# A change to a kernel

A Trainium2 kernel in Tile for eight cores. Each change is traced through the code before it is run; then its result is given, and at the end why.

## The inputs

From the reference program:

~~~python
kernel_name = 'mk_sandwich_d1_jaxref_r8_258cbe'
~~~

The reference program's inputs, by name, type and shape, before any split over the cores:

~~~text
L0_attn_x: bfloat16 [4, 1024, 256]
L0_attn_q_w: bfloat16 [256, 256]
L0_attn_k_w: bfloat16 [256, 256]
L0_attn_v_w: bfloat16 [256, 256]
L0_attn_q_b: bfloat16 [256]
L0_attn_k_b: bfloat16 [256]
L0_attn_v_b: bfloat16 [256]
L0_attn_out_w: bfloat16 [256, 256]
L0_attn_out_b: bfloat16 [256]
L0_ffn_ln1_w: bfloat16 [256]
L0_ffn_ln2_w: bfloat16 [256]
L0_ffn_Wq: bfloat16 [256, 256]
L0_ffn_Wk: bfloat16 [256, 256]
L0_ffn_Wv: bfloat16 [256, 256]
L0_ffn_Wo: bfloat16 [256, 256]
L0_ffn_A: bfloat16 [256, 16]
L0_ffn_B: bfloat16 [16, 1024]
L0_ffn_W_in_base: bfloat16 [1024, 256]
L0_ffn_W_up_base: bfloat16 [1024, 256]
L0_ffn_W_down: bfloat16 [256, 1024]
~~~

## The kernel

This version passes the check below. Parts that the changes do not touch are left out, as marked.

~~~python
import numpy as np
import concourse.tile as tile
import concourse.bass as bass
from concourse import mybir
from concourse.libnrt import PhysicalAddress, get_dma_mask_from_physical, logical_to_physical_core_id
F = mybir.ActivationFunctionType
A = mybir.AluOpType
X = mybir.AxisListType
f32, f16, bf16, i32 = mybir.dt.float32, mybir.dt.float16, mybir.dt.bfloat16, mybir.dt.int32
NEG = -1.0e30
MS = 64.0
GROUPS = [list(range(8))]
def input_shard_spec():
    return {"L0_attn_x": (("core_a", "core_b"), None, None)}
def _consts():
    perm = np.zeros((2, 128, 128), np.float16)
    mask = np.zeros((2, 64, 128), np.float32)
    for h in range(2):
        for i in range(64):
            perm[h, 64 * h + i, i] = 1
            perm[h, 64 * (1 - h) + i, 64 + i] = 1
        mask[h, :, :64] = np.where(np.arange(64)[None, :] <= np.arange(64)[:, None], 0.0, NEG)
        mask[h, :, 64:] = 0.0 if h == 1 else NEG
    mask = np.stack([np.tile(m.reshape(2, 32, 128).transpose(1, 0, 2), (4, 1, 1)) for m in mask])
# ... lines 25 to 52 left out
    rope = np.tile(cs, (4, 1)).reshape(128, 8, 2, 64)
    return perm, mask, sel, r1.reshape(128, 256), r2.reshape(128, 256), fold, shn, kc, np.ascontiguousarray(rope)
def kernel(tc, ins, outs):
    nc = tc.nc
    out = outs[0]
    I = {k: v for k, v in ins.items()}
    PE, ACT, DVE, POOL = nc.tensor, nc.scalar, nc.vector, nc.gpsimd
# ... lines 60 to 74 left out
    with ExitStack() as st:
        cp = st.enter_context(tc.sbuf_pool(name="cp", bufs=1))
        wp = st.enter_context(tc.sbuf_pool(name="wp", bufs=2))
        pp = st.enter_context(tc.sbuf_pool(name="pp", bufs=4))
# ... lines 79 to 82 left out
        def C(shape, dt, name, tag=None):
            return cp.tile(shape, dt, name=name, tag=tag or name)
        def BIG(dt=f32, n=1024):
            return big.tile([128, n], dt, name="bg", tag="bg")
        acc_t = acc.tile([128, 2, 256], f32, name="acc_t")
        turn = {"acc": 0}
        def ACC():
            turn["acc"] ^= 1
            return acc_t[:, turn["acc"], :]
        def MIS(dt=f32):
            return fil.tile([128, 512 if dt == f32 else 1024], dt, name="fl", tag="fl")
        def evac(o, i, eng=None):
            if eng == "act":
                nc.scalar.copy(out=o, in_=i)
            else:
                nc.vector.tensor_copy(out=o, in_=i)
# ... lines 99 to 114 left out
        ident = C([128, 128], f16, "ident"); nc.sync.dma_start(out=ident[:], in_=perm_d[0])
# ... lines 116 to 138 left out
        mask = C([128, 2, 128], bf16, "mask")
# ... lines 140 to 157 left out
        CH = ((0, 4), (4, 2), (6, 2))
# ... lines 159 to 161 left out
        def chunk_view(ts):
            return [t[:, 0:128 * n].rearrange("p (c s i) -> p c s i", c=2, i=64) for t, (_, n) in zip(ts, CH)]
# ... lines 164 to 169 left out
        def rsqrt(y, v):
            n = v.shape[-1]
            b = sp.tile([128, 4], f32, name="rs_b", tag="rs_b")[:, 0:n]
            nc.vector.tensor_scalar(y.bitcast(i32), v.bitcast(i32), -0.5, 1597463007.0, A.mult, A.add)
            for it in range(2):
                nc.vector.tensor_tensor(b, y, y, A.mult)
                nc.vector.scalar_tensor_tensor(b, b, -0.5, v, A.mult, A.mult)
                nc.vector.scalar_tensor_tensor(y, b, 1.5, y, A.add, A.mult)
        def stats(mv, src):
            s6 = sp.tile([128, 6], f32, name="s6", tag="s6")
            nc.vector.bn_stats(s6[:], src)
            nc.vector.bn_aggr(mv, s6[:])
        def wtrans(src, rmat, name, eng, ln=None):
            w = C([128, 2, 512], bf16 if ln is None else f16, name)
            for ic in range(2):
                ps = MIS()
                for oc in range(2):
                    nc.tensor.matmul(ps[:, oc * 256:oc * 256 + 256], src[:, oc, ic * 128:ic * 128 + 128], rmat[:],
                                     start=True, stop=True)
                if ln is None:
                    evac(w[:, ic, :], ps[:, 0:512], eng)
                else:
                    nc.vector.tensor_scalar(w[:, ic, :], ps[:, 0:512], lnwf[:, ln, ic:ic + 1], None, A.mult)
            return w
# ... lines 194 to 210 left out
        ps = MIS()
# ... lines 212 to 216 left out
        xnT = C([128, 2, 1024], f16, "xnT")
        mv = C([128, 8, 2], f32, "mv")
        rst = C([128, 8], f32, "rst")
        for half in range(2):
# ... lines 221 to 223 left out
            va = sp.tile([128, 4], f32, name="va", tag="va")
            nc.vector.tensor_scalar(va[:], mv[:, hs_, 1], 1e-5, None, A.add)
            rsqrt(rst[:, hs_], va[:])
            for s in range(4 * half, 4 * half + 4):
                xn = wp.tile([128, 256], f16, name="xn", tag="xn", bufs=4)
# ... lines 229 to 239 left out
        Q1 = C([128, 4, 512], f16, "Q1")
# ... lines 241 to 245 left out
        def rope_a(ps, bias, tab):
            t = wp.tile([128, 512], f16, name="rt", tag="rt", bufs=3)
            nc.vector.scalar_tensor_tensor(t[:], ps, bias, tab, A.add, A.mult)
            return t
        def rope_b(dst, t, shift, eng):
            if not shift:
                sq = wp.tile([128, 512], bf16, name="sq", tag="sq")
# ... lines 253 to 255 left out
            if shift:
                if eng == "act":
                    nc.scalar.activation(dst, p2, F.Identity, bias=kc[:, 0:1])
                else:
                    nc.vector.tensor_scalar(dst, p2, kc[:, 0:1], None, A.add)
            else:
                nc.tensor.matmul(p2, shn[:], sq[:], start=False, stop=True)
                if eng == "act":
                    nc.scalar.activation(dst, p2, F.Identity, bias=off[:, 0:1])
                else:
                    nc.vector.tensor_scalar(dst, p2, off[:, 0:1], None, A.add)
        def projk(g, half, eng=None):
            T_ = {}
            def a():
                ps = MIS()
                for c in range(2):
                    nc.tensor.matmul(ps[:, 0:512], wkT[:, c, g * 128:g * 128 + 128],
                                     xnT[:, c, half * 512:half * 512 + 512], start=c == 0, stop=c == 1)
                T_["t"] = rope_a(ps[:, 0:512], bcol[:, 1, g:g + 1],
                                 rope[:].rearrange("p s o i -> p (s o i)")[:, half * 512:half * 512 + 512])
            def b():
                rope_b(K1[:, g, half * 512:half * 512 + 512], T_["t"], True, eng)
            return a, b
        def projq(g, eng=None):
            T_ = {}
            def a():
                ps = MIS()
                for c in range(2):
                    nc.tensor.matmul(ps[:, 0:512], wqT[:, c, g * 128:g * 128 + 128], xq[:, c, :, 0, :],
                                     start=c == 0, stop=c == 1)
                T_["t"] = rope_a(ps[:, 0:512], bcol[:, 0, g:g + 1], ropeq[:])
            def b():
                rope_b(Q1[:, g, :], T_["t"], False, eng)
            return a, b
        ropeq = C([128, 512], f32, "ropeq")
        nc.gpsimd.tensor_copy(out=ropeq[:].rearrange("p (s i) -> p s i", s=8), in_=rope[:, :, 0, :])
        def vproj1(kp, eng=None):
            ps = MIS()
            for k2 in range(2):
                kt = kp * 2 + k2
                for c in range(2):
                    nc.tensor.matmul(ps[:, k2 * 256:k2 * 256 + 256], xnT[:, c, kt * 128:kt * 128 + 128],
                                     wvT[:, c, :], start=c == 0, stop=False)
                nc.tensor.matmul(ps[:, k2 * 256:k2 * 256 + 256], ones[0:1, :], brow[0:1, 0, :],
                                 start=False, stop=True)
            evac(V1[:, kp * 2:kp * 2 + 2, :, 0:16],
                 ps[:, 0:512].rearrange("p (k h d) -> p k h d", k=2, d=16), eng)
        oT1, oT2 = {}, {}
        def warm(bgs, n):
            for i in range(n):
                nc.tensor.matmul(bgs[i % 2][:, 0:512], ident[:], xnT[:, 0, 0:512], start=True, stop=True)
        def attn1_units(cq, g, old=None):
            s0, ns = CH[cq]
            nq = ns * 64
            kpu = 512 // nq
            st_ = {}
            def unit(j):
                pts = []
                def S():
                    if j == 0:
                        st_["ac"] = ACC()
                        if g == 0 and old is None:
                            oT1[cq] = C([128, 4, nq], f32, f"oT1_{cq}")
                    bgs = [BIG(), BIG()]
                    warm(bgs, 1)
                    for p, k in [(p, k) for p in range(2) for k in range(kpu)]:
                        kt = kpu * j + k
                        for r in (2 * p, 2 * p + 1):
                            nc.tensor.matmul(bgs[r // 2][:, (r % 2) * 512 + k * nq:(r % 2) * 512 + k * nq + nq],
                                             K1[32 * r:32 * r + 32, g, kt * 128:kt * 128 + 128],
                                             Q1[32 * r:32 * r + 32, g, s0 * 64:s0 * 64 + nq], start=True, stop=True)
                    for bg in bgs:
                        pt = pp.tile([128, 1024], f16, name="p1", tag="p1")
                        nc.scalar.activation(pt[:], bg[:], F.Exp, scale=0.25)
                        pts.append(pt)
                def PV():
                    ac = st_["ac"]
                    for k in range(kpu):
                        kt = kpu * j + k
                        for r in range(4):
                            nc.tensor.matmul(ac[32 * r:32 * r + 32, 0:nq],
                                             V1f[:, kt, 17 * (4 * g + r):17 * (4 * g + r) + 32],
                                             pts[r // 2][:, (r % 2) * 512 + k * nq:(r % 2) * 512 + k * nq + nq],
                                             start=kt == 0, stop=kt == 7)
                    if kt == 7:
                        evac(oT1[cq][:, g, :], ac[:, 0:nq])
                return S, PV
            return [unit(j) for j in range(8 // kpu)]
        def normed_a(oT, t2, flag=None):
            ps = MIS()
            for g in range(4):
                nc.tensor.transpose(ps[:, g * 128:g * 128 + 128], oT[:, g, t2 * 128:t2 * 128 + 128], id32[:])
            p4 = ps[:, 0:512].rearrange("p (h d) -> p h d", d=32)
            if flag is not None:
                c1 = sp.tile([128, 16], f32, name="c1", tag="c1")
                nc.vector.tensor_scalar(c1[:], p4[:, :, 16], 0.01, None, A.is_ge)
                nc.vector.scalar_tensor_tensor(flag, p4[:, :, 16], 60000.0, c1[:], A.is_le, A.mult)
            rc = sp.tile([128, 16], f32, name="rc", tag="rc")
            nc.vector.reciprocal(rc[:], p4[:, :, 16])
            on = wp.tile([128, 256], f16, name="on", tag="on")
            nc.vector.tensor_tensor(on[:].rearrange("p (h d) -> p h d", d=16), p4[:, :, 0:16],
                                    rc[:].unsqueeze(2).to_broadcast([128, 16, 16]), A.mult)
            return on
        def normed_b(on, name):
            p2 = MIS(f16)
            for c in range(2):
                nc.tensor.transpose(p2[:, c * 128:c * 128 + 128], on[:, c * 128:c * 128 + 128], ident[:])
            ot = wp.tile([128, 2, 128], f16, name=name, tag=name)
            evac(ot[:].rearrange("p c q -> p (c q)"), p2[:, 0:256])
            return ot
        x1 = C([128, 4, 256], f32, "x1")
        hsn = C([128, 4, 256], f32, "hsn")
        def post1(cq, check=True):
            t0, nt = CH[cq][0] // 2, CH[cq][1] // 2
            P = {}
            def a():
                P["on"] = [normed_a(oT1[cq], t2, flags[:, t0 + t2, :] if check else None) for t2 in range(nt)]
            def a2():
                P["ot"] = [normed_b(P["on"][t2], f"ot1{t2}") for t2 in range(nt)]
            def b():
                P["ps"] = MIS()
                P["mv"] = sp.tile([128, 2, 2], f32, name="m1", tag="m1")
                for t2 in range(nt):
                    ps = P["ps"][:, t2 * 256:t2 * 256 + 256]
                    for c in range(2):
                        nc.tensor.matmul(ps, P["ot"][t2][:, c, :], woT[:, c, :], start=c == 0, stop=False)
                    nc.tensor.matmul(ps, ones[0:1, :], brow[0:1, 1, :], start=False, stop=True)
                for t2 in range(nt):
                    stats(P["mv"][:, t2, :], P["ps"][:, t2 * 256:t2 * 256 + 256])
                v = sp.tile([128, 2], f32, name="v1", tag="v1")
                r = sp.tile([128, 2], f32, name="r1", tag="r1")
                nc.vector.tensor_scalar(v[:, 0:nt], P["mv"][:, 0:nt, 1], 1e-5, None, A.add)
                rsqrt(r[:, 0:nt], v[:, 0:nt])
                m2 = sp.tile([128, 2, 2], f32, name="m2", tag="m2")
                for t2 in range(nt):
                    y = wp.tile([128, 256], f32, name="y1", tag="y1")
                    nc.vector.tensor_scalar(y[:], P["ps"][:, t2 * 256:t2 * 256 + 256], P["mv"][:, t2, 0:1],
                                            r[:, t2:t2 + 1], A.subtract, A.mult)
                    nc.vector.tensor_tensor(x1[:, t0 + t2, :], y[:], xown[:, t0 + t2, :], A.add)
                    stats(m2[:, t2, :], x1[:, t0 + t2, :])
                w = sp.tile([128, 2, 2], f32, name="w2", tag="w2")
                q = sp.tile([128, 2, 2], f32, name="q2", tag="q2")
                nc.vector.tensor_scalar(w[:, 0, 0:nt], m2[:, 0:nt, 1], 1e-5, None, A.add)
                nc.vector.tensor_scalar(w[:, 1, 0:nt], m2[:, 0:nt, 1], 1.0 + 1e-6, 1e-11, A.mult, A.add)
                if nt == 1:
                    nc.vector.tensor_copy(out=w[:, :, 1], in_=w[:, :, 0])
                rsqrt(q[:].rearrange("p a t -> p (a t)"), w[:].rearrange("p a t -> p (a t)"))
                P["rr"] = []
                for t2 in range(nt):
                    rr = wp.tile([128, 256], f16, name="rr", tag="rr")
                    nc.vector.tensor_scalar(rr[:], x1[:, t0 + t2, :], m2[:, t2, 0:1], q[:, 1, t2:t2 + 1], A.subtract,
                                            A.mult)
                    P["rr"].append(rr)
                for t2 in range(nt):
                    nc.gpsimd.tensor_scalar(hsn[:, t0 + t2, :], x1[:, t0 + t2, :], m2[:, t2, 0:1], q[:, 0, t2:t2 + 1],
                                            A.subtract, A.mult)
            def c():
                p2 = MIS(f16)
                for t2 in range(nt):
                    for cc_ in range(2):
                        o = cc_ * nt * 128 + t2 * 128
                        nc.tensor.transpose(p2[:, o:o + 128], P["rr"][t2][:, cc_ * 128:cc_ * 128 + 128], ident[:])
                evac(aown_x[cq][:, 0:256 * nt], p2[:, 0:256 * nt])
            def d():
                cf = sp.tile([128, 1], f32, name="cf", tag="cf")
                nc.vector.tensor_reduce(cf[:], flags[:].rearrange("p t h -> p (t h)"), X.X, A.add)
                nc.vector.tensor_copy(out=aown_x[2][:, 256:257], in_=cf[:])
            return [a, a2, b, c] + ([d] if check and cq == 2 else [])
        def decide():
            ps = MIS()
            for k, t in enumerate((aown_x[2], aoth_x[2])):
                nc.tensor.matmul(ps[0:1, 0:1], t[:, 256:257], onec[:, 0:1], start=k == 0, stop=k == 1)
            nc.vector.tensor_copy(out=good[0:1, 0:1], in_=ps[0:1, 0:1])
        def redo(cq):
            s0, ns = CH[cq]
            for r in range(4):
                nc.sync.dma_start(out=Q1[32 * r + 16:32 * r + 17, :, s0 * 64:(s0 + ns) * 64],
                                  in_=zero[0:1, :, 0:ns * 64])
            for a in range(2):
                for s4 in range(ns):
                    for r in range(4):
                        for b in range(2):
                            max_piece(cq, a, s4, r, b, Q1, K1)
                max_apply(cq, a, Q1)
            for g in range(4):
                for S, PV in attn1_units(cq, g, oT1[cq]):
                    S()
                    PV()
            for f in post1(cq, False):
                f()
            swap(cq, 1)
        zero = C([1, 4, 256], f16, "zero"); nc.gpsimd.memset(zero[:], 0.0)
        onec = C([128, 1], f16, "onec"); nc.gpsimd.memset(onec[:], 1.0)
        K2 = C([128, 4, 8, 2, 64], f16, "K2")
        Q2 = C([128, 4, 512], f16, "Q2")
        Q2m = C([128, 4, 512], f16, "Q2m")
        Z = [C([128, 2, n, 128], f16, f"Z{c}") for c, (_, n) in enumerate(CH)]
        M = [C([128, 2, n, 4, 2], f32, f"M{c}") for c, (_, n) in enumerate(CH)]
        def proj2q(cq):
            s0, ns = CH[cq]
            nq = ns * 64
            gn = 512 // nq
            for gp in range(4 // gn):
                ps = MIS()
                for g2 in range(gn):
                    g = gn * gp + g2
                    for c in range(2):
                        nc.tensor.matmul(ps[:, g2 * nq:g2 * nq + nq], wq2T[:, c, g * 128:g * 128 + 128],
                                         aown[cq][:, c].rearrange("p s i -> p (s i)"), start=c == 0, stop=c == 1)
                evac(Q2[:, gn * gp:gn * gp + gn, s0 * 64:s0 * 64 + nq], ps[:].rearrange("p (g q) -> p g q", g=gn),
                     "act" if cq else None)
        def proj2k(cq, o, again=0):
            s0, ns = CH[cq]
            nq = ns * 64
            gn = 512 // nq
            src = (aown, (aoth, aoth2)[again])[o][cq]
            for gp in range(4 // gn):
                ps = MIS()
                for g2 in range(gn):
                    g = gn * gp + g2
                    for c in range(2):
                        nc.tensor.matmul(ps[:, g2 * nq:g2 * nq + nq], wk2T[:, c, g * 128:g * 128 + 128],
                                         src[:, c].rearrange("p s i -> p (s i)"), start=c == 0, stop=c == 1)
                k2o, k2i = K2[:, gn * gp:gn * gp + gn, s0:s0 + ns, o, :], ps[:].rearrange("p (g s i) -> p g s i", g=gn, i=64)
                if cq:
                    nc.scalar.activation(k2o, k2i, F.Identity, bias=kc[:, 0:1])
                else:
                    nc.vector.tensor_scalar(k2o, k2i, kc[:, 0:1], None, A.add)
        def proj2v(cq, again=0):
            s0, ns = CH[cq]
            for kp in range(0, ns, 2):
                ps = MIS()
                for k2 in range(2):
                    for o in range(2):
                        src = (aown, (aoth, aoth2)[again])[o][cq]
                        for c in range(2):
                            nc.tensor.matmul(ps[64 * o:64 * o + 64, k2 * 256:k2 * 256 + 256], src[:, c, kp + k2, :],
                                             wv2T[:, c, :], start=c == 0, stop=c == 1)
                evac(V2[:, s0 + kp:s0 + kp + 2, :, 0:16], ps[:].rearrange("p (k h d) -> p k h d", k=2, d=16),
                     "act" if cq else None)
        def max_piece(cq, a, s4, r, b, Q=None, K=None):
            s = CH[cq][0] + s4
            n = 512 if Q is not None else min((s + 1) * 128 - b * 512, 512)
            ps = MIS()
            diag = Q is None and s // 4 == b
            for half in range(2):
                g = 2 * a + half
                nc.tensor.matmul(ps[64 * half:64 * half + 64, 0:n],
                                 (Q2 if Q is None else Q)[32 * r:32 * r + 32, g, s * 64:s * 64 + 64],
                                 (K2[32 * r:32 * r + 32, g].rearrange("p s o i -> p (s o i)") if K is None else
                                  K[32 * r:32 * r + 32, g])[:, b * 512:b * 512 + n],
                                 start=True, stop=not diag)
                for q in range(2 if diag else 0):
                    nc.tensor.matmul(ps[64 * half:64 * half + 64, n - 128:n], sel[32 * r:32 * r + 32, q, :],
                                     mask[32 * r:32 * r + 32, q, :], start=False, stop=q == 1)
            nc.vector.tensor_reduce(M[cq][:, a, s4, r, b:b + 1], ps[:, 0:n], X.X, A.max)
        def max_apply(cq, a, Q=None):
            s0, ns = CH[cq]
            nq = ns * 64
            if s0 >= 4 or Q is not None:
                nc.vector.tensor_tensor(M[cq][:, a, :, :, 0], M[cq][:, a, :, :, 0], M[cq][:, a, :, :, 1], A.max)
            zz = Z[cq][:, a].rearrange("p s (r w) -> p s r w", w=32)
            nc.vector.tensor_scalar(M[cq][:, a, :, :, 0], M[cq][:, a, :, :, 0], 1.0 / MS, None, A.mult)
            nc.vector.tensor_copy(out=zz[:, :, :, 16], in_=M[cq][:, a, :, :, 0])
            nc.vector.tensor_tensor(zz[:, :, :, 17], M[cq][:, a, :, :, 0], zz[:, :, :, 16], A.subtract)
            for half in range(2):
                g = 2 * a + half
                ps = MIS()
                for s4 in range(ns):
                    nc.tensor.matmul(ps[:, s4 * 64:s4 * 64 + 64], Z[cq][64 * half:64 * half + 64, a, s4, :],
                                     ident[64 * half:64 * half + 64, 64 * half:64 * half + 64], start=True, stop=True)
                nc.vector.tensor_tensor((Q2m if Q is None else Q)[:, g, s0 * 64:s0 * 64 + nq], ps[:, 0:nq],
                                        (Q2 if Q is None else Q)[:, g, s0 * 64:s0 * 64 + nq], A.add)
        def maxes(cq, a):
            s0, ns = CH[cq]
            fs = [lambda s4=s4, r=r, b=b: max_piece(cq, a, s4, r, b)
                  for s4 in range(ns) for r in range(4) for b in range((s0 + s4) // 4 + 1)]
            return fs + [lambda: max_apply(cq, a)]
        UN = {0: [[0, 1, 3], [2]], 1: [[0, 1, 2, 3], [4, 5]], 2: [[0, 1, 2, 3], [4, 5, 6, 7]]}
        def attn2_units(cq, g):
            s0_, ns = CH[cq]
            last = s0_ + ns
            st_ = {}
            def unit(ui):
                kts = UN[cq][ui]
                offs, tot, pts = [], 0, []
                for kt in kts:
                    s0 = max(kt, s0_)
                    offs.append((kt, tot, s0, (last - s0) * 64))
                    tot += (last - s0) * 64
                def S():
                    if ui == 0:
                        st_["ac"] = ACC()
                        if g == 0 and cq not in oT2:
                            oT2[cq] = C([128, 4, ns * 64], f32, f"oT2_{cq}")
                    bgs = [BIG(), BIG()]
                    for p, (kt, o, s0, n) in [(p, f) for p in range(2) for f in offs]:
                        for r in (2 * p, 2 * p + 1):
                            nc.tensor.matmul(bgs[p][:, (r % 2) * 512 + o:(r % 2) * 512 + o + n],
                                             K2[32 * r:32 * r + 32, g, kt].rearrange("p o i -> p (o i)"),
                                             Q2m[32 * r:32 * r + 32, g, s0 * 64:s0 * 64 + n],
                                             start=True, stop=kt < s0_)
                        for b in range(2 if kt >= s0_ else 0):
                            for r in (2 * p, 2 * p + 1):
                                c0 = (r % 2) * 512 + o + 32 * b
                                nc.tensor.matmul(bgs[p][:, c0:c0 + 32], mask[32 * r:32 * r + 32, b, :],
                                                 sel[32 * r:32 * r + 32, 0, 0:32], start=False, stop=b == 1)
                    for bg in bgs:
                        pt = pp.tile([128, 2, 512], f16, name="p2", tag="p1")
                        nc.scalar.activation(pt[:, :, 0:tot], bg[:].rearrange("p (h c) -> p h c", h=2)[:, :, 0:tot],
                                             F.Exp, scale=0.25)
                        pts.append(pt)
                def PV():
                    ac = st_["ac"]
                    fin = ui == len(UN[cq]) - 1
                    for kt, o, s0, n in offs:
                        c0 = (s0 - s0_) * 64
                        for r in range(4):
                            nc.tensor.matmul(ac[32 * r:32 * r + 32, c0:c0 + n],
                                             V2f[:, kt, 17 * (4 * g + r):17 * (4 * g + r) + 32],
                                             pts[r // 2][:, r % 2, o:o + n], start=kt == 0,
                                             stop=fin and kt == kts[-1])
                    if fin:
                        evac(oT2[cq][:, g, :], ac[:, 0:ns * 64], "act")
                return S, PV
            return [unit(u) for u in range(len(UN[cq]))]
        def ffn(cq, S_=None):
            s0, ns = CH[cq]
            nq = ns * 64
            nt = nq // 128
            hT = aown[cq]
            S_ = {} if S_ is None else S_
            def hv(c):
                return hT[:, c].rearrange("p s i -> p (s i)")
            def pre():
                if "ha" not in S_:
                    S_["ha"] = wp.tile([16, 256], f32, name="ha", tag="ha")
                ps = MIS()
                for c in range(2):
                    nc.tensor.matmul(ps[0:16, 0:nq], am2[:, c, :], hv(c), start=c == 0, stop=c == 1)
                nc.vector.tensor_copy(out=S_["ha"][:, 0:nq], in_=ps[0:16, 0:nq])
            def mod_a():
                S_["on"] = [normed_a(oT2[cq], t2) for t2 in range(nt)]
            def mod_b():
                S_["ot"] = [normed_b(S_["on"][t2], f"ot2{t2}") for t2 in range(nt)]
            def mod():
                ots = S_["ot"]
                ps = MIS()
                for t2 in range(nt):
                    for c in range(2):
                        nc.tensor.matmul(ps[0:16, t2 * 128:t2 * 128 + 128], wa[:, c, :], ots[t2][:, c, :],
                                         start=c == 0, stop=c == 1)
                th = wp.tile([16, 256], f32, name="th", tag="th")
                nc.scalar.activation(th[:, 0:nq], ps[0:16, 0:nq], F.Tanh)
                S_["pr"] = wp.tile([16, 256], f16, name="pr", tag="pr")
                nc.vector.tensor_tensor(S_["pr"][:, 0:nq], th[:, 0:nq], S_["ha"][:, 0:nq], A.mult)
                if "aT" not in S_:
                    S_["aT"] = wp.tile([128, 8, nq], f16, name="aT", tag=f"aT{nq}", bufs=1)
            fn = 512 // nq
            def gate(fp):
                pk = [MIS(), MIS()]
                for k in range(2):
                    for f2 in range(fn):
                        f = fn * fp + f2
                        o = f2 * nq
                        ps = pk[k]
                        for c in range(2):
                            nc.tensor.matmul(ps[:, o:o + nq], wiT[:, k, c, f * 128:f * 128 + 128], hv(c),
                                             start=c == 0, stop=k == 1 and c == 1)
                        if k == 0:
                            nc.tensor.matmul(ps[:, o:o + nq], bm[:, f * 128:f * 128 + 128], S_["pr"][:, 0:nq],
                                             start=False, stop=True)
                tg = wp.tile([128, 512], f32, name="tg", tag="tg")
# ... lines 629 to 632 left out
            def down(t2):
# ... lines 634 to 638 left out
                y = wp.tile([128, 256], f32, name="y2", tag="y2")
                nc.vector.tensor_tensor(y[:], ps[:, 0:256], hsn[:, t, :], A.add)
                m3 = sp.tile([128, 2], f32, name="m3", tag="m3")
                stats(m3[:], y[:])
                r4_ = sp.tile([128, 1], f32, name="r4_", tag="r4_")
                v4_ = sp.tile([128, 1], f32, name="v4_", tag="v4_")
                nc.vector.tensor_scalar(v4_[:], m3[:, 1:2], 1e-5, None, A.add)
                rsqrt(r4_[:], v4_[:])
                nc.vector.tensor_scalar(y[:], y[:], m3[:, 0:1], r4_[:], A.subtract, A.mult)
                nc.vector.tensor_tensor(yout[t][:], y[:], x1[:, t, :], A.add)
                gather(t)
                store(t)
            return ([pre, mod_a, mod_b, mod] + [lambda fp=fp: gate(fp) for fp in range(8 // fn)] +
                    [lambda t2=t2: down(t2) for t2 in range(nt)] + [S_])
        for t in gat + aoth_x + aoth_r:
            nc.gpsimd.memset(t[:], 0.0)
        cc = st.enter_context(tc.collective(replica_groups=GROUPS,
                                            shared_outs=[t[:] for t in aoth_x + aoth_r] + [t[:] for t in gat], sems=10))
        def phys(arm, rank):
            lg = arm.logical - arm.logical % 8 + rank
            return logical_to_physical_core_id(lg, arm.node_id_4 & 1, trn_type="TRN2")
        def swap(cq, again=0):
            to, k = (aoth_x, aoth_r)[again][cq], (cq, 7 + cq)[again]
            for arm in tc.SwitchCoreId([mybir.EngineType.Pool], n=512):
                me = arm.logical % 8
                dst = phys(arm, me ^ 1)
                pa = PhysicalAddress.from_phys(dst)
                mask_ = get_dma_mask_from_physical(arm.pa.phys, dst)
                cc.remote_dma(to[:], aown_x[cq][:], remote_sem=cc.sems[k], pid=pa.pnc, routing_id=pa.rid,
                              dma_engine_mask=mask_)
                inc = bin(get_dma_mask_from_physical(dst, arm.pa.phys)).count("1")
                cc.wait_inc(cc.sems[k], inc, acquire=[to[:]])
        def gather(t):
            for arm in tc.SwitchCoreId([mybir.EngineType.Pool], n=512):
                me = arm.logical % 8
                dst = phys(arm, 0)
                pa = PhysicalAddress.from_phys(dst)
                cc.remote_dma(gat[t][:, me, :], yout[t][:], remote_sem=cc.sems[3 + t], pid=pa.pnc,
                              routing_id=pa.rid, dma_engine_mask=get_dma_mask_from_physical(arm.pa.phys, dst))
                if me == 0:
                    inc = sum(bin(get_dma_mask_from_physical(phys(arm, r), dst)).count("1") for r in range(8))
                    cc.wait_inc(cc.sems[3 + t], inc, acquire=[gat[t][:]])
        orr = out.rearrange("b (t s o i) d -> t s i b o d", s=2, o=2, i=64)
        def store(t):
            for s2 in range(2):
                for b in range(4):
                    nc.sync.dma_start(out=orr[t, s2, :, b, :, :], in_=gat[t][64 * s2:64 * s2 + 64, 2 * b:2 * b + 2, :])
        T = {}
        def weave(units, fillers, lead=0):
            n, m = len(units), len(fillers)
            done = 0
            for i, (S, PV) in enumerate(units):
                S()
                if pend:
                    pend.pop()()
                pend.append(PV)
                want = -(-m * (i + 1) // n)
                while done < want:
                    fillers[done]()
                    done += 1
        pend = []
        def flush():
            while pend:
                pend.pop()()
        def w_wo():
            nonlocal woT
            woT = wplain(wn["out"], "woT", None)
        def w_q2():
            nonlocal wq2T
            wq2T = wtrans(wn["Wq"], r2, "wq2T", None, 0)
        def w_k2():
            nonlocal wk2T
            wk2T = wtrans(wn["Wk"], r2, "wk2T", None, 0)
        def w_v2():
            nonlocal wv2T
            wv2T = wplain(wn["Wv"], "wv2T", None, 0)
        def w_a():
            nc.gpsimd.tensor_scalar(am2[:, 0, :], am[:, 0, :], lnwf[:, 1, 0:1], 0.1, A.mult, A.mult)
            nc.gpsimd.tensor_scalar(am2[:, 1, :], am[:, 1, :], lnwf[:, 1, 1:2], 0.1, A.mult, A.mult)
            ps = MIS()
            for c in range(2):
                for oc in range(2):
                    nc.tensor.matmul(ps[:, c * 16:c * 16 + 16], wn["Wo"][:, oc, c * 128:c * 128 + 128], am[:, oc, :],
                                     start=oc == 0, stop=oc == 1)
            evac(wa[:].rearrange("p a b -> p (a b)"), ps[:, 0:32])
        def w_in(k, c):
            ps = MIS(bf16)
            for f in range(8):
                nc.tensor.transpose(ps[:, f * 128:f * 128 + 128], win[:, k, f, c * 128:c * 128 + 128], identb[:])
            nc.vector.tensor_scalar(wiT[:, k, c, :], ps[:, 0:1024], lnwf[:, 1, c:c + 1], None, A.mult)
        def w_dn0():
            w_dn(0)
        def w_dn1():
            w_dn(1)
        def w_dn(c):
            ps = MIS(bf16)
            for f in range(8):
                nc.tensor.transpose(ps[:, f * 128:f * 128 + 128], wdn[:, c, f * 128:f * 128 + 128], identb[:])
            nc.vector.tensor_scalar(wdT[:, :, c * 128:c * 128 + 128], ps[:].rearrange("p (f q) -> p f q", f=8), 0.5, None,
                                    A.mult)
        woT = wq2T = wk2T = wv2T = None
        wa = C([128, 2, 16], f16, "wa")
# ... lines 741 to 750 left out
        def pj(g):
            (a0, b0), (a1, b1), (qa, qb) = projk(g, 0), projk(g, 1), projq(g)
            return [a0, a1, b0, qa, b1, qb]
        for z in Z:
            nc.gpsimd.memset(z[:], 0.0)
        A1 = [[u for g in range(4) for u in attn1_units(c, g)] for c in range(3)]
        A2 = [[u for g in range(4) for u in attn2_units(c, g)] for c in range(3)]
        def p2(cq, which):
            return {"q": [lambda: proj2q(cq)], "k0": [lambda: proj2k(cq, 0)], "k1": [lambda: proj2k(cq, 1)],
                    "v": [lambda: proj2v(cq)]}[which]
        order = st.enter_context(tc.manual_schedule(engines={mybir.EngineType.PE}))
        v = [lambda kp=kp: vproj1(kp) for kp in range(4)]
        j1 = pj(1)
        weave(A1[0][0:4], [v[0], j1[0], v[1], j1[1], j1[2], v[2], j1[3], j1[4], v[3], j1[5]])
        weave(A1[0][4:8], pj(2) + [w_wo])
        weave(A1[0][8:12], pj(3) + [w_q2, w_k2])
        weave(A1[0][12:16], [w_v2, w_a, lambda: w_in(0, 0)])
        P0, P1, P2 = post1(0), post1(1), post1(2)
        m0, m1, m2 = [maxes(c, 0) + maxes(c, 1) for c in range(3)]
        weave(A1[1], [w_dn0] + P0[0:2] + [w_dn1] + P0[2:3] + [lambda: w_in(0, 1), lambda: w_in(1, 0), lambda: w_in(1, 1)] +
              P0[3:4] + [lambda: swap(0)] + p2(0, "q") + p2(0, "k0"))
        weave(A1[2], P1[0:1] + p2(0, "k1") + P1[1:2] + p2(0, "v") + P1[2:3] + m0[0:12] + P1[3:4] + [lambda: swap(1)] +
              m0[12:] + p2(1, "q") + p2(1, "k0"))
        weave(A2[0], P2[0:1] + p2(1, "k1") + P2[1:2] + p2(1, "v") + P2[2:3] + m1[0:10] + P2[3:5] +
              [lambda: swap(2)] + m1[10:17] + p2(2, "q") + p2(2, "k0") + m1[17:])
        f0, f1, f2 = ffn(0), ffn(1), ffn(2)
        weave(A2[1], p2(2, "k1") + p2(2, "v") + f0[0:2] + m2[0:5] + f0[2:3] + m2[5:10] + f0[3:4] + m2[10:17] + [decide])
        weave(A2[2][0:4], m2[17:] + f0[4:8])
        flush()
        rv = nc.values_load(good[0:1, 0:1], min_val=0, max_val=16384)
        with tc.If(rv < 16384):
            for c in range(3):
                redo(c)
            for c in range(3):
                for f in p2(c, "q") + p2(c, "k0"):
                    f()
                proj2k(c, 1, 1)
                proj2v(c, 1)
                for f in maxes(c, 0) + maxes(c, 1):
                    f()
            for c in range(3):
                for g in range(4 if c < 2 else 2):
                    for S, PV in attn2_units(c, g):
                        S()
                        PV()
            for f in ffn(0, f0[-1])[0:8]:
                f()
        weave(A2[2][4:8], f1[0:2] + f0[8:9] + f1[2:3] + f0[9:10] + f1[3:7] + f2[0:1])
        flush()
        for f in f2[1:-1]:
            f()
~~~

## The check

Each version is built for the chip and then run in the instruction-level simulator with its race detector on. The run must end, and the outputs must be finite and agree with the reference within bounds. A version can fail by a data race, a semaphore race, a deadlock, NaN or inf, wrong values, a read of memory that it has not written, or a refusal by the build. The simulator fills memory that was never written with NaN and refuses most reads of bytes that still belong to an earlier tile. Tile gives a tile its slot at its first write; tiles of one tag take their slots in the order in which the code first writes them, while other ready work may be reordered; a deadlock over slots is found when the kernel is built.

## Change 1, to the kernel above

~~~diff
--- before.py
+++ after.py
@@ -301,9 +301,8 @@
             evac(V1[:, kp * 2:kp * 2 + 2, :, 0:16],
                  ps[:, 0:512].rearrange("p (k h d) -> p k h d", k=2, d=16), eng)
         oT1, oT2 = {}, {}
-        def warm(bgs, n):
-            for i in range(n):
-                nc.tensor.matmul(bgs[i % 2][:, 0:512], ident[:], xnT[:, 0, 0:512], start=True, stop=True)
+        def warm(bg):
+            nc.tensor.matmul(bg[:, 0:512], ident[:], xnT[:, 0, 0:512], start=True, stop=True)
         def attn1_units(cq, g, old=None):
             s0, ns = CH[cq]
             nq = ns * 64
@@ -311,23 +310,23 @@
             st_ = {}
             def unit(j):
                 pts = []
-                def S():
-                    if j == 0:
+                def S(p):
+                    if j == 0 and p == 0:
                         st_["ac"] = ACC()
                         if g == 0 and old is None:
                             oT1[cq] = C([128, 4, nq], f32, f"oT1_{cq}")
-                    bgs = [BIG(), BIG()]
-                    warm(bgs, 1)
-                    for p, k in [(p, k) for p in range(2) for k in range(kpu)]:
+                    bg = BIG()
+                    if p == 0:
+                        warm(bg)
+                    for k in range(kpu):
                         kt = kpu * j + k
                         for r in (2 * p, 2 * p + 1):
-                            nc.tensor.matmul(bgs[r // 2][:, (r % 2) * 512 + k * nq:(r % 2) * 512 + k * nq + nq],
+                            nc.tensor.matmul(bg[:, (r % 2) * 512 + k * nq:(r % 2) * 512 + k * nq + nq],
                                              K1[32 * r:32 * r + 32, g, kt * 128:kt * 128 + 128],
                                              Q1[32 * r:32 * r + 32, g, s0 * 64:s0 * 64 + nq], start=True, stop=True)
-                    for bg in bgs:
-                        pt = pp.tile([128, 1024], f16, name="p1", tag="p1")
-                        nc.scalar.activation(pt[:], bg[:], F.Exp, scale=0.25)
-                        pts.append(pt)
+                    pt = pp.tile([128, 1024], f16, name="p1", tag="p1")
+                    nc.scalar.activation(pt[:], bg[:], F.Exp, scale=0.25)
+                    pts.append(pt)
                 def PV():
                     ac = st_["ac"]
                     for k in range(kpu):
@@ -339,7 +338,7 @@
                                              start=kt == 0, stop=kt == 7)
                     if kt == 7:
                         evac(oT1[cq][:, g, :], ac[:, 0:nq])
-                return S, PV
+                return lambda: S(0), lambda: S(1), PV
             return [unit(j) for j in range(8 // kpu)]
         def normed_a(oT, t2, flag=None):
             ps = MIS()
@@ -436,11 +435,12 @@
                     for r in range(4):
                         for b in range(2):
                             max_piece(cq, a, s4, r, b, Q1, K1)
-                max_apply(cq, a, Q1)
+                max_apply_a(cq, a, Q1)
+                max_apply_b(cq, a, Q1)
             for g in range(4):
-                for S, PV in attn1_units(cq, g, oT1[cq]):
-                    S()
-                    PV()
+                for u in attn1_units(cq, g, oT1[cq]):
+                    for f in u:
+                        f()
             for f in post1(cq, False):
                 f()
             swap(cq, 1)
@@ -509,28 +509,33 @@
                     nc.tensor.matmul(ps[64 * half:64 * half + 64, n - 128:n], sel[32 * r:32 * r + 32, q, :],
                                      mask[32 * r:32 * r + 32, q, :], start=False, stop=q == 1)
             nc.vector.tensor_reduce(M[cq][:, a, s4, r, b:b + 1], ps[:, 0:n], X.X, A.max)
-        def max_apply(cq, a, Q=None):
+        def max_apply_a(cq, a, Q=None):
             s0, ns = CH[cq]
-            nq = ns * 64
             if s0 >= 4 or Q is not None:
                 nc.vector.tensor_tensor(M[cq][:, a, :, :, 0], M[cq][:, a, :, :, 0], M[cq][:, a, :, :, 1], A.max)
             zz = Z[cq][:, a].rearrange("p s (r w) -> p s r w", w=32)
-            nc.vector.tensor_scalar(M[cq][:, a, :, :, 0], M[cq][:, a, :, :, 0], 1.0 / MS, None, A.mult)
-            nc.vector.tensor_copy(out=zz[:, :, :, 16], in_=M[cq][:, a, :, :, 0])
-            nc.vector.tensor_tensor(zz[:, :, :, 17], M[cq][:, a, :, :, 0], zz[:, :, :, 16], A.subtract)
+            nc.vector.tensor_scalar(zz[:, :, :, 16], M[cq][:, a, :, :, 0], 1.0 / MS, None, A.mult)
+            nc.vector.scalar_tensor_tensor(zz[:, :, :, 17], M[cq][:, a, :, :, 0], 1.0 / MS, zz[:, :, :, 16], A.mult,
+                                           A.subtract)
+        def max_apply_b(cq, a, Q=None):
+            s0, ns = CH[cq]
+            nq = ns * 64
+            ps = MIS()
             for half in range(2):
-                g = 2 * a + half
-                ps = MIS()
                 for s4 in range(ns):
-                    nc.tensor.matmul(ps[:, s4 * 64:s4 * 64 + 64], Z[cq][64 * half:64 * half + 64, a, s4, :],
+                    nc.tensor.matmul(ps[:, half * nq + s4 * 64:half * nq + s4 * 64 + 64],
+                                     Z[cq][64 * half:64 * half + 64, a, s4, :],
                                      ident[64 * half:64 * half + 64, 64 * half:64 * half + 64], start=True, stop=True)
-                nc.vector.tensor_tensor((Q2m if Q is None else Q)[:, g, s0 * 64:s0 * 64 + nq], ps[:, 0:nq],
-                                        (Q2 if Q is None else Q)[:, g, s0 * 64:s0 * 64 + nq], A.add)
-        def maxes(cq, a):
+            nc.vector.tensor_tensor((Q2m if Q is None else Q)[:, 2 * a:2 * a + 2, s0 * 64:s0 * 64 + nq],
+                                    ps[:, 0:2 * nq].rearrange("p (g q) -> p g q", g=2),
+                                    (Q2 if Q is None else Q)[:, 2 * a:2 * a + 2, s0 * 64:s0 * 64 + nq], A.add)
+        def maxes(cq):
             s0, ns = CH[cq]
-            fs = [lambda s4=s4, r=r, b=b: max_piece(cq, a, s4, r, b)
-                  for s4 in range(ns) for r in range(4) for b in range((s0 + s4) // 4 + 1)]
-            return fs + [lambda: max_apply(cq, a)]
+            l0, l1 = [[lambda a=a, s4=s4, r=r, b=b: max_piece(cq, a, s4, r, b)
+                       for s4 in range(ns) for r in range(4) for b in range((s0 + s4) // 4 + 1)] for a in range(2)]
+            aa = [lambda a=a: max_apply_a(cq, a) for a in range(2)]
+            ab = [lambda a=a: max_apply_b(cq, a) for a in range(2)]
+            return l0 + aa[0:1] + l1[0:3] + ab[0:1] + l1[3:] + aa[1:], ab[1:]
         UN = {0: [[0, 1, 3], [2]], 1: [[0, 1, 2, 3], [4, 5]], 2: [[0, 1, 2, 3], [4, 5, 6, 7]]}
         def attn2_units(cq, g):
             s0_, ns = CH[cq]
@@ -543,28 +548,27 @@
                     s0 = max(kt, s0_)
                     offs.append((kt, tot, s0, (last - s0) * 64))
                     tot += (last - s0) * 64
-                def S():
-                    if ui == 0:
+                def S(p):
+                    if ui == 0 and p == 0:
                         st_["ac"] = ACC()
                         if g == 0 and cq not in oT2:
                             oT2[cq] = C([128, 4, ns * 64], f32, f"oT2_{cq}")
-                    bgs = [BIG(), BIG()]
-                    for p, (kt, o, s0, n) in [(p, f) for p in range(2) for f in offs]:
+                    bg = BIG()
+                    for kt, o, s0, n in offs:
                         for r in (2 * p, 2 * p + 1):
-                            nc.tensor.matmul(bgs[p][:, (r % 2) * 512 + o:(r % 2) * 512 + o + n],
+                            nc.tensor.matmul(bg[:, (r % 2) * 512 + o:(r % 2) * 512 + o + n],
                                              K2[32 * r:32 * r + 32, g, kt].rearrange("p o i -> p (o i)"),
                                              Q2m[32 * r:32 * r + 32, g, s0 * 64:s0 * 64 + n],
                                              start=True, stop=kt < s0_)
                         for b in range(2 if kt >= s0_ else 0):
                             for r in (2 * p, 2 * p + 1):
                                 c0 = (r % 2) * 512 + o + 32 * b
-                                nc.tensor.matmul(bgs[p][:, c0:c0 + 32], mask[32 * r:32 * r + 32, b, :],
+                                nc.tensor.matmul(bg[:, c0:c0 + 32], mask[32 * r:32 * r + 32, b, :],
                                                  sel[32 * r:32 * r + 32, 0, 0:32], start=False, stop=b == 1)
-                    for bg in bgs:
-                        pt = pp.tile([128, 2, 512], f16, name="p2", tag="p1")
-                        nc.scalar.activation(pt[:, :, 0:tot], bg[:].rearrange("p (h c) -> p h c", h=2)[:, :, 0:tot],
-                                             F.Exp, scale=0.25)
-                        pts.append(pt)
+                    pt = pp.tile([128, 2, 512], f16, name="p2", tag="p1")
+                    nc.scalar.activation(pt[:, :, 0:tot], bg[:].rearrange("p (h c) -> p h c", h=2)[:, :, 0:tot],
+                                         F.Exp, scale=0.25)
+                    pts.append(pt)
                 def PV():
                     ac = st_["ac"]
                     fin = ui == len(UN[cq]) - 1
@@ -577,7 +581,7 @@
                                              stop=fin and kt == kts[-1])
                     if fin:
                         evac(oT2[cq][:, g, :], ac[:, 0:ns * 64], "act")
-                return S, PV
+                return lambda: S(0), lambda: S(1), PV
             return [unit(u) for u in range(len(UN[cq]))]
         def ffn(cq, S_=None):
             s0, ns = CH[cq]
@@ -685,17 +689,20 @@
                     nc.sync.dma_start(out=orr[t, s2, :, b, :, :], in_=gat[t][64 * s2:64 * s2 + 64, 2 * b:2 * b + 2, :])
         T = {}
         def weave(units, fillers, lead=0):
-            n, m = len(units), len(fillers)
+            n, m = 3 * len(units) - 2, len(fillers)
             done = 0
-            for i, (S, PV) in enumerate(units):
-                S()
-                if pend:
-                    pend.pop()()
-                pend.append(PV)
-                want = -(-m * (i + 1) // n)
-                while done < want:
-                    fillers[done]()
-                    done += 1
+            for i, (S0, S1, PV) in enumerate(units):
+                for k in range(3):
+                    if k < 2:
+                        (S0, S1)[k]()
+                    else:
+                        if pend:
+                            pend.pop()()
+                        pend.append(PV)
+                    want = -(-m * (3 * i + k - 1) // n)
+                    while done < want:
+                        fillers[done]()
+                        done += 1
         pend = []
         def flush():
             while pend:
@@ -766,16 +773,16 @@
         weave(A1[0][8:12], pj(3) + [w_q2, w_k2])
         weave(A1[0][12:16], [w_v2, w_a, lambda: w_in(0, 0)])
         P0, P1, P2 = post1(0), post1(1), post1(2)
-        m0, m1, m2 = [maxes(c, 0) + maxes(c, 1) for c in range(3)]
+        (m0, e0), (m1, e1), (m2, e2) = [maxes(c) for c in range(3)]
         weave(A1[1], [w_dn0] + P0[0:2] + [w_dn1] + P0[2:3] + [lambda: w_in(0, 1), lambda: w_in(1, 0), lambda: w_in(1, 1)] +
               P0[3:4] + [lambda: swap(0)] + p2(0, "q") + p2(0, "k0"))
         weave(A1[2], P1[0:1] + p2(0, "k1") + P1[1:2] + p2(0, "v") + P1[2:3] + m0[0:12] + P1[3:4] + [lambda: swap(1)] +
-              m0[12:] + p2(1, "q") + p2(1, "k0"))
+              m0[12:] + p2(1, "q") + e0 + p2(1, "k0"))
         weave(A2[0], P2[0:1] + p2(1, "k1") + P2[1:2] + p2(1, "v") + P2[2:3] + m1[0:10] + P2[3:5] +
-              [lambda: swap(2)] + m1[10:17] + p2(2, "q") + p2(2, "k0") + m1[17:])
+              [lambda: swap(2)] + m1[10:17] + p2(2, "q") + m1[17:] + p2(2, "k0") + e1)
         f0, f1, f2 = ffn(0), ffn(1), ffn(2)
         weave(A2[1], p2(2, "k1") + p2(2, "v") + f0[0:2] + m2[0:5] + f0[2:3] + m2[5:10] + f0[3:4] + m2[10:17] + [decide])
-        weave(A2[2][0:4], m2[17:] + f0[4:8])
+        weave(A2[2][0:4], m2[17:] + f0[4:5] + e2 + f0[5:8])
         flush()
         rv = nc.values_load(good[0:1, 0:1], min_val=0, max_val=16384)
         with tc.If(rv < 16384):
@@ -786,13 +793,13 @@
                     f()
                 proj2k(c, 1, 1)
                 proj2v(c, 1)
-                for f in maxes(c, 0) + maxes(c, 1):
+                for f in maxes(c)[0] + maxes(c)[1]:
                     f()
             for c in range(3):
                 for g in range(4 if c < 2 else 2):
-                    for S, PV in attn2_units(c, g):
-                        S()
-                        PV()
+                    for u in attn2_units(c, g):
+                        for f in u:
+                            f()
             for f in ffn(0, f0[-1])[0:8]:
                 f()
         weave(A2[2][4:8], f1[0:2] + f0[8:9] + f1[2:3] + f0[9:10] + f1[3:7] + f2[0:1])
~~~

### Trace

1. Hunks in order.
   - `warm(bg)`: one 512-column matmul into a `bg` tile (PSUM, tag "bg").
   - `attn1_units`: `S` splits into `S(0)`, `S(1)`, each with one `BIG()` and one "p1" tile.
   - `redo`: calls `max_apply_a`, then `max_apply_b`, and runs each unit as three functions.
   - `max_apply`: split. Part a writes columns 16 and 17 of `Z[cq]`. Part b puts both halves into one `MIS()` tile and does one add into `Q2m`.
   - `maxes(cq)`: returns a list over both `a` and a one-entry tail.
   - `attn2_units`: the same split as `attn1_units`.
   - `weave`: three steps per unit, `n = 3 * len(units) - 2`.
   - Schedule lines: `e0`, `e1`, `e2` are placed; the fallback block is adapted.

2. `warm` and `S(p)`. The old call `warm(bgs, 1)` touched only `bgs[0]`, which is now the `p == 0` tile. Warm covers all 128 rows and the following r=0 matmuls use rows 0-31, so their rows overlap; those matmuls have `start=True` and together replace the data in columns 0:512. For r=1 the columns start at 512, the next 2 KiB bank. `pts` receives entry 0 from `S(0)` and entry 1 from `S(1)`, and `PV` reads `pts[r // 2]`. Both entries exist, because `PV` is pushed at k=2.

3. "p1" slots: `bufs=4`. When unit i runs `S(0)` and `S(1)`, unit i-1 still holds two tiles and unit i-2 has had its `PV` popped at step k=2 of unit i-1. That is 2 + 2 = 4. Each "bg" tile is freed by its own Exp, emitted directly after its matmuls. No wait on slots forms a cycle here.

4. `weave` arithmetic. At i=0, k=0, `want = -(m//n)`, at most 0. At i=0, k=1 it is 0. At i=0, k=2 it is ceil(m/n), after the pop of the previous `PV`. At the last unit, k=2: 3(len-1)+1 = n, so want = m. Every filler therefore runs within its weave, and none runs before the first unit's `S0` and `S1`. For `post1`, `a` follows the pop that writes `oT1[cq][:, 3]`.

5. First weave: 4 units, n=10, m=10, want = 3i+k-1. `v[0]` runs at i=0,k=2; `v[1]` at i=1,k=1; `v[2]` at i=2,k=1; `v[3]` at i=3,k=1. PV0 pops at i=1,k=2, PV1 at i=2,k=2, PV2 at i=3,k=2 and PV3 in the next weave. Each V1 pair is written before its `PV`. The "rt" tiles (bufs=3): a0, a1, b0, qa, b1, qb peak at two live. That place holds.

6. `max_apply_a`. Is the arithmetic unchanged? `zz[..16]` = M/64 rounded to f16, and `zz[..17]` = M*(1/64) - `zz[..16]`. The old text scaled M in place first; 1/64 is exact, so the values agree. M has no later reader expecting the scaled value, since `max_piece` rewrites it before `redo` and the fallback use it. All operands are in SBUF at partition 0. The argument order matches the `rsqrt` use of `scalar_tensor_tensor`.

7. `max_apply_b`, shape. For cq=0, nq=256: halves fill columns 0:256 and 256:512, exactly 2 KiB. For cq=1,2 nq=128: 256 columns. The add covers g = 2a, 2a+1, matching `half`. Every group is `start=True, stop=True`, so a cleared written-bit harms no open sum.

8. `max_apply_b`, rows. Half 0 contracts partitions 0-63, half 1 partitions 64-127, and both now write one bank over all 128 partitions; before, each half had its own `MIS()`. The Trainium skill's PSUM page says that different row tiles may not access the same bank at the same time and leaves synchronisation to software. Nothing between the s4=3 matmul of half 0 and the s4=0 matmul of half 1 separates them except queue order. This is a real hazard for the chip; whether the two accesses meet depends on their overlap in the array.

9. `maxes` list lengths. For cq=0: l0 = 4*4*1 = 16, so m0 = 16+1+3+1+13+1 = 35. For cq=1 and 2: 2*4*2 = 16 pieces, also 35. Indices: 0-15 pieces of a=0, 16 `max_apply_a(.,0)`, 17-19 three pieces of a=1, 20 `max_apply_b(.,0)`, 21-33 pieces, 34 `max_apply_a(.,1)`. The tail is `max_apply_b(.,1)`.

10. Placement for chunks 0 and 1. All of `m0` and `e0` lies in the A1[2] weave, before A2[0]. All of `m1` and `e1` lies in the A2[0] weave, before A2[1]. `Q2m` is complete for both when read.

11. Placement for chunk 2. The A2[1] weave still ends with `m2[10:17] + [decide]`. In the old list index 16 was the whole `max_apply(2, 0)`, which wrote `Q2m` for g=0,1. In the new list index 16 is only `max_apply_a(2, 0)`, which writes `Z[2]`. The write to `Q2m[:, 0:2, 384:512]` is index 20, inside `m2[17:]`, which is a filler of `weave(A2[2][0:4], m2[17:] + f0[4:5] + e2 + f0[5:8])`.

12. Does any earlier line write those bytes? `max_apply_b(0, 0)` writes columns 0:256 and `max_apply_b(1, 0)` writes 256:384. `Q2m` is created by `C(...)` with no memset on the printed lines. The fallback block comes after this weave. No printed line writes columns 384:512 earlier.

13. First trip of that weave: by step 4, `S0` of A2[2][0] (cq=2, g=0, kts 0..3) is emitted before any filler. It has `s0 = max(0, 6) = 6`, n = 128, and streams `Q2m[32 * r:32 * r + 32, 0, 384:512]`. PE is under `manual_schedule`, so its matmuls keep this order. Tile orders accesses by program order, so the later write at index 20 becomes a write after this read, not its source. The bytes were never written, on every schedule. `S1` repeats it for r=2,3.

14. How far does it go? With 4 units, n=10 and m=18+1+1+3 = 23, index 20 of `m2` is filler 4. Want is ceil(2.3)=3 at i=0,k=2 and ceil(4.6)=5 at i=1,k=0. Thus unit 0 is entirely before it, and `S0` of unit 1 also. Unit 0 feeds Exp and then oT2[2], so garbage would reach the result.

15. `e2` for g=2,3: `max_apply_b(2, 1)` runs in this weave and A2[2][4:8] comes after it, so that pair is ready. The fallback runs `maxes(c)[0] + maxes(c)[1]` completely before its units. Left-out lines (`down`, `gate`, `rope_b`, parts of setup) do not bear on the finding.

16. Weighing: step 8 is a possible PSUM conflict between row tiles, dependent on overlap. Step 13 is certain: the first unit of chunk 2 reads a part of `Q2m` before any instruction fills it. The forecast is a failure by a read of never-written memory, since `m2[10:17]` was left at the old cut while the list changed.

Verdict before the run: it reads memory that it has not written, or goes out of bounds (chance of passing: 3 in 100).

### Result

The version failed with a data race.

~~~text
concourse.bass_interp.WorkerRaceCondition: Worker process crashed during simulation: 3 (exit code 1), 4 (exit code 1), 5 (exit code 1), 6 (exit code 1), 7 (exit code 1), 8 (exit code 1)
Worker 3 raised bass_rust.PsumBankConflict: PSUM bank conflict (core 2): PE WRITE(fl_3929) and the earlier PE WRITE(fl_3929) both use PSUM bank 6, partitions 0-31, and nothing orders them: the earlier instruction is PE instruction #2094 and engine PE is only synchronized with PE instructions through #2044. PSUM collision: two Tensor Engine matmuls from different row tiles (stationary operands at SBUF partitions 0 and 64, tiling mode 64x128) write the same PSUM bank quadrant (partitions 0-127 and 0-127) without ordering. The PE array runs different row tiles of one tiling mode concurrently; on  [cut]
Prior Instruction I-3933 :  PE Matmult out=[dt.float32@fl_3929_set+192:[[512, 128], [1, 64]]] in=[dt.float16@ident_137_set:[[128, 64], [1, 64]], dt.float16@Z0_354_set+384:[[1024, 64], [1, 128]]] start_tensor_calc=True stop_tensor_calc=True tile_size=(64, 128) tile_position=(0, 0) ldweights=False  layer=timed_kernel
Current Instruction I-3934 :  PE Matmult out=[dt.float32@fl_3929_set+256:[[512, 128], [1, 64]]] in=[dt.float16@ident_137_set+8256:[[128, 64], [1, 64]], dt.float16@Z0_354_set+65536:[[1024, 64], [1, 128]]] start_tensor_calc=True stop_tensor_calc=True tile_size=(64, 128) tile_position=(64, 0) ldweights=False  layer=timed_kernel
Prior Instruction Traceback:
File "kernel.py", line 779, in kernel
weave(A1[2], P1[0:1] + p2(0, "k1") + P1[1:2] + p2(0, "v") + P1[2:3] + m0[0:12] + P1[3:4] + [lambda: swap(1)] +
File "kernel.py", line 704, in weave
fillers[done]()
File "kernel.py", line 537, in <lambda>
ab = [lambda a=a: max_apply_b(cq, a) for a in range(2)]
~~~

## Trying a fix

Step 8 names the first fault. The message's pair I-3933 and I-3934 is its s4=3 of half 0 (ident partitions 0-63, offset +192) and s4=0 of half 1 (partitions 64-127, offset +256), both in `fl_3929`, bank 6; the core line is cut. The merged `ps = MIS()` of `max_apply_b` set it off. A repair needs one row tile per bank. Contracting all 128 partitions, with `ident` columns choosing the half, keeps the shared tile and single add. Step 13 holds a second fault, not reached by this run: `m2[10:17]` must become `m2[10:21]`, so that index 20 fills `Q2m` for g=0,1 before A2[2] starts.

~~~diff
--- before.py
+++ after.py
@@ -525,6 +525,6 @@
                 for s4 in range(ns):
                     nc.tensor.matmul(ps[:, half * nq + s4 * 64:half * nq + s4 * 64 + 64],
-                                     Z[cq][64 * half:64 * half + 64, a, s4, :],
-                                     ident[64 * half:64 * half + 64, 64 * half:64 * half + 64], start=True, stop=True)
+                                     Z[cq][:, a, s4, :],
+                                     ident[:, 64 * half:64 * half + 64], start=True, stop=True)
             nc.vector.tensor_tensor((Q2m if Q is None else Q)[:, 2 * a:2 * a + 2, s0 * 64:s0 * 64 + nq],
                                     ps[:, 0:2 * nq].rearrange("p (g q) -> p g q", g=2),
@@ -782,6 +782,6 @@
               [lambda: swap(2)] + m1[10:17] + p2(2, "q") + m1[17:] + p2(2, "k0") + e1)
         f0, f1, f2 = ffn(0), ffn(1), ffn(2)
-        weave(A2[1], p2(2, "k1") + p2(2, "v") + f0[0:2] + m2[0:5] + f0[2:3] + m2[5:10] + f0[3:4] + m2[10:17] + [decide])
-        weave(A2[2][0:4], m2[17:] + f0[4:5] + e2 + f0[5:8])
+        weave(A2[1], p2(2, "k1") + p2(2, "v") + f0[0:2] + m2[0:5] + f0[2:3] + m2[5:10] + f0[3:4] + m2[10:21] + [decide])
+        weave(A2[2][0:4], m2[21:] + f0[4:5] + e2 + f0[5:8])
         flush()
         rv = nc.values_load(good[0:1, 0:1], min_val=0, max_val=16384)
~~~

All matmuls of `max_apply_b` now use the full-height row tile, so queue order is enough within the bank. The other half's rows meet zeros of `ident`; `Z` is zeroed and then filled with finite maxima on all partitions, so sums keep their values. A non-finite maximum would now spread between halves, which is unlikely. Index 20 runs before A2[2] starts, and its `Q2` and `Z` inputs come earlier. A further fault in the three-step weave remains the main risk. Chance of passing: 87 in 100.

The patched version passed the check.

The run confirms that the patched version passes; it was not run on a chip. Two sentences of the try need correction. The message does name core 2; what is missing is the end of its collision sentence and the traceback frame inside `max_apply_b`. A repair also does not strictly need one row tile per bank: a wait that orders the second half's matmuls after the first's would serve too. The patch cures the bank conflict and keeps the single tile and single add. The two halves no longer sit on separate row tiles, and they lose their independence: a non-finite value in one half would reach the other through a zero of `ident`. The `m2[10:21]` hunk was not tested alone, so it is not proven by itself.

## Why change 1 failed

The deciding rule stands on the Trainium skill's PSUM page: different row tiles may not write one bank at the same time, and software must order them. Disjoint columns do not help.

Before the change each half had its own `MIS()` tile. Live tiles occupy separate banks, and reuse of a slot waits for the add that read the earlier half.

The fault is real on a chip: the page measured collision error 1004 for such pairs at four or more fp32 columns per matmul. Each here writes 64.

The trace in hindsight. Step 16 went wrong. Step 8 had the exact pair and the rule, but left it hanging on "whether the two accesses meet". It was then ranked below step 13 as merely "possible". The check asks for ordering, and step 8 had already shown that only queue order existed, which the PSUM page does not accept between row tiles.

Program order was not compared either. `m0[12:]` sits in the A1[2] weave, ahead of A2[2], so the bank conflict comes first on PE's fixed schedule.

The `Q2m` fault of steps 11 to 14 holds on recount: `m2[10:17]` stops before index 20, and want is 3, then 5, around the first units of chunk 2. Step 14 is too wide only in calling unit 0 "entirely before it": its `S0` and `S1` are, but its `PV` pops at i=1, k=2, after that filler has run at i=1, k=0. The failing run did not reach this fault, so its outcome was never seen. The patched version does not have it. The other counts, 35 entries in `maxes` and 23 fillers, are right.

To carry over. When matmuls from different row tiles of one tiling mode write the same quadrant of one PSUM bank, queue order does not order them, even at disjoint columns: give each row tile its own bank, use one row tile, or put a wait or an explicit drain between them. When two faults are found on an engine whose order `manual_schedule` fixes, as PE's here, rank them by which weave emits its instructions first.
